# A change to a kernel

A Trainium2 kernel in raw Bass. Each change is traced through the code before it is run; then its result is given, and at the end why.

## The inputs

From the reference program:

~~~python
kernel_name = 'mk_vit_tower_cls_d2_tok_img768_r4_21bc3a'
~~~

The reference program's inputs, by name, type and shape:

~~~text
x: float32 [8, 224, 224, 3]
cls_tok: float32 [1, 1, 192]
L0_tok_W0: float32 [192, 192]
L0_tok_b0: float32 [192]
L0_tok_W1: float32 [768, 192]
L0_tok_b1: float32 [192]
L0_tok_W2: float32 [3072, 192]
L0_tok_b2: float32 [192]
L0_attn_W_qkv: float32 [192, 576]
L0_attn_b_qkv: float32 [576]
L0_ffn_gate_weight: float32 [16, 192]
L0_ffn_Wg: float32 [16, 768, 192]
L0_ffn_Wu: float32 [16, 768, 192]
L0_ffn_Wd: float32 [16, 192, 768]
L0_ffn_Ws_g: float32 [384, 192]
L0_ffn_Ws_u: float32 [384, 192]
L0_ffn_Ws_d: float32 [192, 384]
L1_attn_Wq: float32 [192, 192]
L1_attn_Wkv: float32 [192, 192]
L1_attn_Wo_ctx: float32 [192, 192]
L1_attn_bo_ctx: float32 [192]
L1_attn_Wo_lat: float32 [192, 192]
L1_attn_bo_lat: float32 [192]
L1_attn_ln_g: float32 [16]
L1_attn_ln_b: float32 [16]
L1_ffn_w_router: float32 [8, 192]
L1_ffn_expert_bias: float32 [8]
L1_ffn_Wg: float32 [8, 384, 192]
L1_ffn_Wu: float32 [8, 384, 192]
L1_ffn_Wd: float32 [8, 192, 384]
L1_ffn_sg: float32 [384, 192]
L1_ffn_su: float32 [384, 192]
L1_ffn_sd: float32 [192, 384]
~~~

## The kernel

This version passes the check below. Parts that the changes do not touch are left out, as marked.

~~~python
from contextlib import ExitStack
import numpy as np
import concourse.bass as bass
from concourse import mybir
F32 = mybir.dt.float32
BF16 = mybir.dt.bfloat16
I32 = mybir.dt.int32
U32 = mybir.dt.uint32
ALU = mybir.AluOpType
ACT = mybir.ActivationFunctionType
AX_X = mybir.AxisListType.X
B = 8
D = 192
DC, DP = 2, 96
SEQ = 1030
TOK = B * SEQ
T = 103
NC = SEQ // T
HB = B // 2
W4 = HB * T
EPS = 1e-5
ALPHA = float(np.float32(0.99))
PATCH = ((8, 784, 192), (16, 196, 768), (32, 49, 3072))
E0, F0, CAP = 16, 768, 1030
ES = [(t, min(128, CAP - 128 * t)) for t in range(-(-CAP // 128))]
ET = len(ES)
FS0 = 384
E1, F1 = 8, 384
# ... lines 29 to 34 stand in the diff
        return ctx.enter_context(nc.sbuf_tensor(name, shape, dt))
    def sem(name):
        sems.append(nc.alloc_semaphore(name))
        return sems[-1]
    def clear():
# ... lines 40 to 43 left out
def spread(row, partitions):
    return row.rearrange("(a n) -> a n", a=1).broadcast_to([partitions, row.shape[0]])
def phase_patches(nc, psum, inp, h0):
    with ExitStack() as ctx:
        sb, sem = names(ctx, nc)
# ... lines 49 to 51 left out
        bias = sb("tok_bias", [128, 3, 2, D])
# ... lines 53 to 130 left out
        def _(dve):
            with dve.Fori(0, PAIRS // 2) as i:
                for half in range(2):
                    done = i * (2 * NJ) + half * NJ
                    dve.wait_ge(rows_out[half], i * 96)
                    for j, (size, img, tiles) in enumerate(JOBS):
# ... lines 137 to 141 left out
                        dve.tensor_tensor(filled(size, half, img, tiles),
                                          psum[0:ROWS[size], j % 8, 0:n * D].rearrange("p (a d) -> p a d", a=n),
                                          bias[0:ROWS[size], size, 0:n, :], ALU.add).then_inc(rows_ready, 1)
        @block.scalar
        def _(act):
            for size in range(3):
                for k in range(2):
                    act.dma_start(bias[:, size, k, :], spread(inp[f"L0_tok_b{size}"], 128)).then_inc(weights_in, 16)
# ... lines 150 to 161 left out
                    for img in range(2):
                        rows = h_img[bass.ds(first + img, 1), :, :].rearrange("b n d -> (b n) d")
                        act.dma_start(rows[981:1030, :], o32[49 * img:49 * img + 49, half, :]).then_inc(rows_out[half], 16)
            for half in range(2):
                act.wait_ge(rows_out[half], PAIRS // 2 * 96)
# ... lines 167 to 191 stand in the diff
        mv = sb("ret_mv", [T, 2, B, 2])
        std = sb("ret_std", [T, 2, B])
# ... lines 194 to 219 stand in the diff
        def bank(k, rows, width):
            return psum[0:rows, k, 0:width]
# ... lines 222 to 237 stand in the diff
            def store(c):
                sp.wait_ge(h_ready, c * 4 + 4)
                for lanes in LANES:
                    sp.dma_start(chunk_rows(h1, c, D)[lanes], h_out[lanes]).then_inc(h_stored, 16)
                sp.wait_ge(x_ready, c * 8 + 8)
                for lanes in LANES:
                    sp.dma_start(chunk_rows(xg, c, D)[lanes], x_out[lanes]).then_inc(x_stored, 16)
            with sp.Fori(0, NC // 2 - 1) as i:
# ... lines 246 to 250 left out
                    store(c)
            for c in (NC - 2, NC - 1):
                store(c)
            sp.wait_ge(h_stored, 32 * NC)
# ... lines 255 to 274 stand in the diff
                    for m in range(DC):
                        for b in range(HB):
                            last = pe.transpose(psum[0:DP, 2 * g + m, b * T:(b + 1) * T],
                                                x_out[:, g * HB + b, m * DP:(m + 1) * DP], ident[0:T, 0:T])
                        last.then_inc(xT_full, 1)
            def chunk(c, after_first):
                pe.wait_ge(h_ready, c * 4)
                for g in range(2):
                    pe.wait_ge(xn_ready, c * 8 + (4 * g + 4))
                    for m in range(DC):
                        for b in range(HB):
                            last = pe.transpose(psum[0:DP, 2 * g + m, b * T:(b + 1) * T],
# ... lines 287 to 328 stand in the diff
                        at = slice(b * T, (b + 1) * T)
# ... lines 330 to 342 stand in the diff
            with pe.Fori(1, NC) as c:
                chunk(c, True)
            pe.wait_ge(h_ready, NC * 4)
# ... lines 346 to 356 stand in the diff
                        act.wait_ge(xT_full, c * 4 + (2 * g + m + 1))
                        act.activation(x1T[:, m, g * HB:(g + 1) * HB, bass.ds(c * T, T)],
# ... lines 359 to 393 stand in the diff
                last.then_inc(stats_ready[n], 1)
                dve.wait_ge(stats_ready[n], c + 1)
                dve.memset(pad[:], 0.0)
                for b in range(B):
                    last = dve.bn_aggr(mv[:, n, b, :], stats[:, n, b, :])
                last.then_inc(moments_ready[n], 1)
                dve.wait_ge(std_ready[n], c + 1)
                dve.reciprocal(rstd[:, n, :], std[:, n, :]).then_inc(rstd_ready[n], 1)
                dve.wait_ge(rstd_ready[n], c + 1)
                for b in range(B):
# ... lines 404 to 427 stand in the diff
                    dve.tensor_tensor(pT[:, g * W4:(g + 1) * W4], bank(g, T, W4), dmask[:], ALU.mult) \
                        .then_inc(p_ready, 1)
                dve.wait_ge(h_stored, c * 32)
                dve.wait_ge(x_ready, c * 8)
                for p in range(4):
                    dve.wait_ge(o_full, c * 4 + (p + 1))
                    dve.tensor_tensor(h_out[:, 2 * p:2 * p + 2, :],
                                      bank((2, 3, 0, 1)[p], T, 2 * D).rearrange("p (b d) -> p b d", b=2),
                                      h_in[:, half, 2 * p:2 * p + 2, :], ALU.add).then_inc(h_ready, 1)
# ... lines 437 to 443 stand in the diff
                dve.wait_ge(x_stored, c * 32)
                dve.wait_ge(xT_full, c * 4)
                dve.wait_ge(h_ready, c * 4 + 4)
                layernorm(1, c, h_out, x_out, x_ready)
            dve.wait_ge(h_loaded[0], 32)
            layernorm(0, 0, h_in[:, 0], xn, xn_ready)
            take_xnT(0)
            with dve.Fori(0, NC // 2 - 1) as i:
                for half in range(2):
                    chunk(i * 2 + half, i, half, True)
            chunk(NC - 2, NC // 2 - 1, 0, True)
            chunk(NC - 1, NC // 2 - 1, 1, False)
def phase_route(nc, psum, inp, h1, xg, x1T, y, ids):
# ... lines 457 to 459 left out
    GT = W4 // T
    ROUND = 1.5 * 2.0 ** 23
    assert 2 * LOOPS * W4 == TOK and NC == LOOPS
    with ExitStack() as ctx:
        sb, sem = names(ctx, nc)
        gate = sb("rt_gate", [DP, DC, E0])
        gpad = sb("rt_gpad", [DP, DC, B, 128])
        same = sb("rt_same", [128, 128])
        before = sb("rt_before", [128, 128])
        ident = sb("rt_ident", [128, 128])
# ... lines 470 to 489 left out
        small = sb("rt_small", [128, 8])
# ... lines 491 to 506 left out
        consts_in, consts_ready = sem("rt_consts_in"), sem("rt_consts_ready")
# ... lines 508 to 518 left out
        g_full, u_full = sem("sh_g_full"), sem("sh_u_full")
# ... lines 520 to 529 left out
        def _(sp):
            for dst, src in ((gate[:], inp["gateT"].rearrange("(c p) e -> p c e", c=DC)),
# ... lines 532 to 536 left out
                sp.dma_start(dst, src).then_inc(consts_in, 16)
# ... lines 538 to 548 left out
        def _(pool):
# ... lines 550 to 558 left out
            pool.wait_ge(scores_out, 32 * NC)
# ... lines 560 to 577 left out
        def _(pe):
            pe.wait_ge(consts_in, 16 * 9)
# ... lines 580 to 600 left out
            def sums(n, weights, rhs, bank):
                pe.wait_ge(step, n)
                pe.matmul(psum[:, bank, 0:1], weights[:], rhs, start=True, stop=True).then_inc(sums_full, 1)
# ... lines 604 to 634 left out
        def shared_silu(act, j):
            for f in range(FC):
                act.wait_ge(g_full, j * FC + (f + 1))
                act.wait_ge(hT_ready, j * FC + (f - 1)) if f else act.wait_ge(hT_ready, j * FC)
                act.activation(silu[:, f % 2, :], psum[:, 2 * (f % 2), 0:W4], ACT.Silu).then_inc(silu_ready, 1)
        @block.scalar
        def _(act):
            for s, n in enumerate((W4, W4, SEQ - 2 * W4)):
                act.wait_ge(logits_full, s + 1)
                act.activation(score[:, s * W4:s * W4 + n], psum[:, s, 0:n], ACT.Sigmoid).then_inc(score_ready, 1)
            with act.Fori(0, LOOPS) as j:
                shared_silu(act, j)
            for n, dst in enumerate((hiT, loT, scT)):
                for s, c0 in enumerate(range(0, NC, 4)):
                    w = min(4, NC - c0)
                    act.wait_ge(turned, 3 * n + s + 1)
                    act.activation(dst[:, c0:c0 + w, :], psum[0:T, s, 0:w * 128].rearrange("p (c n) -> p c n", c=w),
                                   ACT.Identity).then_inc(turned_out, 1)
# ... lines 653 to 670 left out
        def _(dve):
# ... lines 672 to 675 left out
            dve.wait_ge(consts_in, 16 * 9)
# ... lines 677 to 743 left out
            with dve.Fori(0, NC) as c:
# ... lines 745 to 747 left out
                dve.tensor_tensor(hit[:], hi_c.unsqueeze(2).to_broadcast([T, 128, ET]),
                                  iota_hi[:].unsqueeze(1).to_broadcast([T, 128, ET]), ALU.is_equal).then_inc(hit_ready, 1)
# ... lines 750 to 773 left out
def phase_experts(nc, psum, inp, xg, y, ids):
# ... lines 775 to 780 left out
    NP = len(PAIRS)
    with ExitStack() as ctx:
        sb, sem = names(ctx, nc)
        ident = sb("ex_ident", [128, 128])
# ... lines 785 to 790 left out
        to = sb("ex_to", [128, 2, ET], I32)
# ... lines 792 to 802 left out
        xT_full, xT_ready = sem("ex_xT_full"), sem("ex_xT_ready")
        g_full, u_full = sem("ex_g_full"), sem("ex_u_full")
# ... lines 805 to 811 left out
        def _(sp):
            sp.dma_start(ident[:], inp["ident"]).then_inc(ident_in, 16)
            with sp.Fori(0, E0 // 2) as i:
                for half in range(2):
                    e = i * 2 + half
                    sp.wait_ge(used[half], i)
                    for dst, src, at in ((wg, "e0_gT", 0), (wu, "e0_uT", 64)):
                        w = inp[src][bass.ds(e, 1)].rearrange("a k n -> k (a n)")
                        sp.dma_start(dst[:, half, :], w[0:128]).then_inc(weights_in[half], 16)
# ... lines 821 to 868 left out
        def turn(pe, e, half, n):
            at, width = CUTS[n]
            for m in range(DC):
                j = n * DC + m
                if j < 2:
                    pe.wait_ge(xT_ready, e * G2)
                else:
                    pe.wait_ge(xT_ready, e * G2 + (j - 1))
# ... lines 877 to 882 left out
        def _(pe):
            def up(e, half):
                for n, (at, width) in enumerate(CUTS):
                    pe.wait_ge(xT_ready, e * G2 + DC * (n + 1))
                    for f in range(FC):
# ... lines 888 to 905 left out
                        g.then_inc(g_full, 1)
# ... lines 907 to 938 left out
        def _(act):
            with act.Fori(0, E0) as e:
                for n, (at, width) in enumerate(CUTS):
                    for f in range(FC):
                        j = n * FC + f
                        act.wait_ge(g_full, e * UP + (j + 1))
# ... lines 945 to 948 left out
        def _(dve):
# ... lines 950 to 953 left out
            def take_rows(e, n):
                at, width = CUTS[n]
                for m in range(DC):
                    dve.wait_ge(xT_full, e * G2 + (n * DC + m + 1))
                    if m == 0:
                        dve.tensor_copy(xT[:, 0, at:at + width], psum[:, 6, 0:width]).then_inc(xT_ready, 1)
                    else:
                        dve.tensor_copy(xT[0:64, 1, at:at + width], psum[64:128, 7, 0:width])
                        dve.tensor_copy(xT[64:128, 1, at:at + width], psum[64:128, 7, 0:width]).then_inc(xT_ready, 1)
# ... lines 963 to 1000 left out
KT = 8
REST = SEQ - KT * 128
TILES = [(t, 128 * t, 128) for t in range(KT)] + [(KT, KT * 128, REST)]
HV = 32
# ... lines 1005 to 1011 left out
        last = dve.bn_stats(stats[0:n, t, :], rows[0:n, t, :])
# ... lines 1013 to 1016 left out
        last = dve.bn_aggr(mv[0:n, t, :], stats[0:n, t, :])
# ... lines 1018 to 1024 left out
def phase_heads(nc, psum, inp, y, qk_parts, v_rows):
# ... lines 1026 to 1029 left out
    with ExitStack() as ctx:
        sb, sem = names(ctx, nc)
        w = sb("hd_w", [DP, DC, NQ])
        ident = sb("hd_ident", [128, 128])
# ... lines 1034 to 1037 left out
        eps = sb("hd_eps", [128, 1])
        rows = sb("hd_rows", [128, KT + 1, D])
        xn = sb("hd_xn", [128, KT + 1, D])
        xnT = sb("hd_xnT", [DP, DC, SEQ])
# ... lines 1042 to 1059 left out
        consts_in, set_up = sem("hd_consts_in"), sem("hd_set_up")
        rows_in = sem("hd_rows_in")
        ln = [sem(f"hd_{n}") for n in ("stats_ready", "moments_ready", "std_ready", "rstd_ready")]
        xn_ready = sem("hd_xn_ready")
        xT_full, xT_ready = sem("hd_xT_full"), sem("hd_xT_ready")
# ... lines 1065 to 1070 left out
        v_step, v_ready = sem("hd_v_step"), sem("hd_v_ready")
        sq_ready, vstd_ready = sem("hd_sq_ready"), sem("hd_vstd_ready")
        parts_out, v_stored = sem("hd_parts_out"), sem("hd_v_stored")
        NT = KT + 1
# ... lines 1075 to 1079 left out
        def _(sp):
            for dst, src in ((w[:, :, 0:D], inp["L1_attn_Wq"].rearrange("(c p) n -> p c n", c=DC)),
# ... lines 1082 to 1087 left out
                sp.dma_start(dst, src).then_inc(consts_in, 16)
            sp.wait_ge(set_up, 7)
            def load(b):
                src = image(y, b)
                sp.dma_start(rows[:, 0:KT, :], src[0:KT * 128].rearrange("(t p) d -> p t d", p=128)).then_inc(rows_in, 16)
                sp.dma_start(rows[0:REST, KT, :], src[KT * 128:SEQ]).then_inc(rows_in, 16)
            def store(b):
                sp.wait_ge(p3_ready, b * NB_R + NB_R)
                sp.dma_start(qk_parts[bass.ds(b, 1)].rearrange("b s c p n -> p (b s) c n"), parts[:]).then_inc(parts_out, 16)
                sp.wait_ge(v_ready, b * 2 + 2)
                dst = image(v_rows, b)
# ... lines 1099 to 1103 left out
            with sp.Fori(0, B - 1) as b:
                sp.wait_ge(xn_ready, b * NT + NT)
# ... lines 1106 to 1111 left out
        def _(pool):
            pool.memset(eps[:], EPS).then_inc(set_up, 1)
# ... lines 1114 to 1169 left out
        def _(act):
# ... lines 1171 to 1175 left out
            def root(b):
                act.wait_ge(ln[1], b + 1)
                act.activation(std[:], mv[:, :, 1], ACT.Sqrt, bias=eps[:]).then_inc(ln[2], 1)
# ... lines 1179 to 1256 left out
def phase_attend(nc, psum, inp, qk_parts, v_rows, o_parts):
    R6 = 6 * DH
    RM = R6 + 3
    QH = 4
# ... lines 1261 to 1268 left out
    RING = 3
    LAT_OUT, LAT_MAX, TURN = 9, 11, 13
    AHEAD = 12
    with ExitStack() as ctx:
        sb, sem = names(ctx, nc)
        identb = sb("at_identb", [128, 128], BF16)
        ident = sb("at_ident", [128, 128])
# ... lines 1276 to 1279 left out
        PL = sb("at_pl", [128, QH * 256])
# ... lines 1281 to 1287 left out
        none = sb("at_none", [1, 3])
# ... lines 1289 to 1292 left out
        s_full, s_free = sem("at_s_full"), sem("at_s_free")
        m_step = sem("at_m_step")
        st_full, exp_ready = sem("at_st_full"), sem("at_exp_ready")
# ... lines 1296 to 1309 left out
        PRO = CT * QH + 3 + (NB - AHEAD) * 2
# ... lines 1311 to 1323 left out
        def _(sp):
# ... lines 1325 to 1336 left out
            def load_values(b, u):
                src = image(v_rows, b)[:, u * QH * HV:(u + 1) * QH * HV]
# ... lines 1339 to 1364 left out
        def _(pool):
# ... lines 1366 to 1375 left out
            def store(b, u, g, jobs):
                pool.wait_ge(s_free, jobs)
                pool.wait_ge(o_ready, 2 * g + 2)
                dst = o_parts[bass.ds(b, 1), u].rearrange("b p n -> (b p) n")
# ... lines 1380 to 1389 left out
        def _(pe):
# ... lines 1391 to 1413 left out
            def latent_values(u, g, base, n):
                pe.wait_ge(s_free, base + (n + 1))
                pe.wait_ge(exp_ready, g * ST_N + (EXP0 + QH * CT + LATS))
                bank = 3 + 2 * ((PRO + n) % 2)
# ... lines 1418 to 1527 left out
        def _(dve):
# ... lines 1529 to 1551 left out
            def rows_out(base, n):
                dve.wait_ge(s_full, base + (n + 1))
                bank = psum[:, 3 + 2 * ((PRO + n) % 2), :]
# ... lines 1555 to 1586 left out
GS = WS // 128
PAD = WS
# ... lines 1589 to 1593 left out
def phase_project(nc, psum, inp, o_parts, recips, h2, h3, x3T, logits, xg):
    NT = len(TC)
# ... lines 1596 to 1600 left out
    with ExitStack() as ctx:
        sb, sem = names(ctx, nc)
        wo = sb("pr_wo", [128, 2, QUADS, D])
        bias = sb("pr_bias", [128, 2, D])
        ident = sb("pr_ident", [128, 128])
        router = sb("pr_router", [DP, DC, E1])
        eps = sb("pr_eps", [128, 1])
# ... lines 1608 to 1611 left out
        on = sb("pr_on", [128, QUADS, SEQ])
# ... lines 1613 to 1615 left out
        xn = sb("pr_xn", [128, NT, D])
# ... lines 1617 to 1622 left out
        zeroed, consts_in = sem("pr_zeroed"), sem("pr_consts_in")
# ... lines 1624 to 1629 left out
        xn_ready, xT_full, xT_ready, xT_kept = sem("pr_xn_ready"), sem("pr_xT_full"), sem("pr_xT_ready"), sem("pr_xT_kept")
# ... lines 1631 to 1637 left out
        def _(sp):
# ... lines 1639 to 1643 left out
            with sp.Fori(0, B // 2) as i:
                for half in range(2):
# ... lines 1646 to 1650 left out
                    for j in range(4):
                        src = recips.rearrange("b (q j) n -> b j q n", j=4)[bass.ds(b, 1), j]
# ... lines 1653 to 1683 left out
        def _(pe):
# ... lines 1685 to 1694 left out
            def turn(b):
                for m in range(DC):
                    for s, (at, w) in enumerate(CUTS):
# ... lines 1698 to 1700 left out
                        pe.wait_ge(xn_ready, b * NT + (tiles[-1][0] + 1))
# ... lines 1702 to 1705 left out
                pe.wait_ge(xT_ready, b * NX + NX)
# ... lines 1707 to 1722 left out
        def _(act):
            act.wait_ge(zeroed, 6)
            for n, name in enumerate(("ctx", "lat")):
                heads = inp[f"L1_attn_Wo_{name}"].rearrange("(q j d) n -> j d q n", j=4, d=DH)
                for j in range(4):
                    act.dma_start(wo[32 * j:32 * j + DH, n, :, :], heads[j]).then_inc(consts_in, 16)
                act.dma_start(bias[:, n, :], spread(inp[f"L1_attn_bo_{name}"], 128)).then_inc(consts_in, 16)
            for dst, src in ((ident[:], inp["ident"]), (router[:], inp["routerT"].rearrange("(c p) e -> p c e", c=DC))):
                act.dma_start(dst, src).then_inc(consts_in, 16)
            tiles_logits = logits.rearrange("p (t b) e -> p t b e", b=B)
            with act.Fori(0, B) as b:
                act.wait_ge(h3_ready, b * NJ + NJ)
                for dst, src in by_tiles(image(h3, b), hout):
                    act.dma_start(dst, src).then_inc(h3_stored, 16)
                act.wait_ge(ln[1], b + 1)
                act.activation(std[:], mv[:, :, 1], ACT.Sqrt, bias=eps[:]).then_inc(ln[2], 1)
                act.wait_ge(xn_ready, b * NT + NT)
                for dst, src in by_tiles(image(xg[PAD:PAD + TOK, 0:D], b), xn):
                    act.dma_start(dst, src).then_inc(x3_stored, 16)
                act.wait_ge(xT_kept, b)
                act.wait_ge(l_full, b)
                for m in range(DC):
                    for s, (at, w) in enumerate(CUTS):
                        k = m * len(CUTS) + s
                        act.wait_ge(xT_full, b * NX + (k + 1))
                        act.activation(xT[:, m, at:at + w], psum[0:DP, 5 + k % 2, 0:w], ACT.Identity).then_inc(xT_ready, 1)
# ... lines 1749 to 1756 left out
        def _(dve):
# ... lines 1758 to 1761 left out
            def image_steps(b, i, half, following):
                dve.wait_ge(h3_stored, b * 48)
                dve.wait_ge(xn_ready, b * NT)
# ... lines 1765 to 1780 left out
            dve.wait_ge(consts_in, CONSTS)
# ... lines 1782 to 1787 left out
def phase_dispatch(nc, psum, inp, h3, x3T, logits, y, xg, ids, chunk_expert, chunk_hot):
    N = NTC * B
    NP = B * E1
# ... lines 1791 to 1796 left out
    with ExitStack() as ctx:
        sb, sem = names(ctx, nc)
        ident = sb("di_ident", [128, 128])
        ebias = sb("di_ebias", [128, E1])
        order = sb("di_order", [128, E1])
        before = sb("di_before", [NP, NP])
        same = sb("di_same", [NP, NP])
# ... lines 1804 to 1821 left out
        small = sb("di_small", [NP, 8])
# ... lines 1823 to 1844 left out
        zeroed, consts_in, tables = sem("di_zeroed"), sem("di_consts_in"), sem("di_tables")
# ... lines 1846 to 1854 left out
        g_full, u_full = sem("di_g_full"), sem("di_u_full")
# ... lines 1856 to 1864 left out
        def _(sp):
            for dst, src in ((ident[:], inp["ident"]), (ebias[:], spread(inp["L1_ffn_expert_bias"], 128)),
# ... lines 1867 to 1872 left out
                sp.dma_start(dst, src).then_inc(consts_in, 16)
# ... lines 1874 to 1920 left out
        def _(pe):
            pe.wait_ge(consts_in, CONSTS)
# ... lines 1923 to 1932 left out
            pe.matmul(psum[0:NP, 4, 0:1], lower[:], small[:, 3:4], start=True, stop=True).then_inc(sums, 1)
# ... lines 1934 to 1953 left out
        def _(act):
            act.wait_ge(exp_in, 1)
            act.activation(expd[:], pick[:], ACT.Exp).then_inc(exp_ready, 1)
            with act.Fori(0, B) as b:
                for s, (at, w) in enumerate(CUTS):
                    for f in range(FC):
                        j = s * FC + f
                        act.wait_ge(g_full, b * UP + (j + 1))
# ... lines 1962 to 1964 left out
        def _(dve):
# ... lines 1966 to 1973 left out
            dve.wait_ge(consts_in, CONSTS)
# ... lines 1975 to 2066 left out
            with dve.Fori(0, B) as b:
# ... lines 2068 to 2070 left out
                dve.tensor_tensor(hit[:], here(hi).to_broadcast([128, NK, NSL]),
                                  iota_hi[:].unsqueeze(1).to_broadcast([128, NK, NSL]), ALU.is_equal).then_inc(hit_ready, 1)
# ... lines 2073 to 2106 left out
def phase_mixture(nc, psum, inp, xg, y, ids, chunk_expert, chunk_hot):
# ... lines 2108 to 2110 left out
    NP = len(PAIRS)
    RING = 3
    TURNS = NCH // RING
    assert TURNS * RING == NCH
    with ExitStack() as ctx:
        sb, sem = names(ctx, nc)
        ident = sb("mx_ident", [128, 128])
# ... lines 2118 to 2123 left out
        to = sb("mx_to", [128, RING, GS], I32)
# ... lines 2125 to 2136 left out
        xT_full, xT_ready = sem("mx_xT_full"), sem("mx_xT_ready")
        g_full, u_full = sem("mx_g_full"), sem("mx_u_full")
# ... lines 2139 to 2145 left out
        def _(sp):
            sp.dma_start(ident[:], inp["ident"]).then_inc(ident_in, 16)
            with sp.Fori(0, TURNS) as i:
                for r in range(RING):
# ... lines 2150 to 2153 left out
                    for dst, src, at in ((wg, "e1_gT", 0), (wu, "e1_uT", 64)):
                        w = inp[src][bass.ds(e, 1)].rearrange("a k n -> k (a n)")
                        sp.dma_start(dst[:, r, :], w[0:128]).then_inc(weights_in[r], 16)
# ... lines 2157 to 2160 left out
        def _(pool):
# ... lines 2162 to 2175 left out
            def scatter(c, r):
                pool.tensor_copy(to[:, r, :], ids[:, bass.ds(c * GS, GS)]).then_inc(to_ready, 1)
# ... lines 2178 to 2202 left out
        def _(pe):
            def turn(c, r):
                pe.wait_ge(xT_ready, c * DC)
# ... lines 2206 to 2212 left out
            def up(c, r, odd):
                pe.wait_ge(xT_ready, c * DC + DC)
                for f in range(FC):
# ... lines 2216 to 2233 left out
                    g.then_inc(g_full, 1)
# ... lines 2235 to 2261 left out
        def _(act):
            with act.Fori(0, TURNS) as i:
                for r in range(RING):
                    c = i * RING + r
                    for f in range(FC):
                        s = (f + r) % 2
                        act.wait_ge(g_full, c * FC + (f + 1))
# ... lines 2269 to 2271 left out
        def _(dve):
            def take_rows(c, r, n_gathered):
# ... lines 2274 to 2280 left out
                for m in range(DC):
                    dve.wait_ge(xT_full, c * DC + (m + 1))
                    if m == 0:
                        dve.tensor_copy(xT[:, 0, :], psum[:, 6, 0:WS]).then_inc(xT_ready, 1)
                    else:
                        dve.tensor_copy(xT[0:64, 1, :], psum[64:128, 7, 0:WS])
                        dve.tensor_copy(xT[64:128, 1, :], psum[64:128, 7, 0:WS]).then_inc(xT_ready, 1)
# ... lines 2288 to 2317 left out
def build(nc, inp, out):
# ... lines 2319 to 2323 left out
    v_rows = nc.dram_tensor("v_rows", (TOK, HEADS * HV), F32, kind="Internal").ap()
    o_parts = nc.dram_tensor("o_parts", (B, QUADS, 128, SEQ), F32, kind="Internal").ap()
    recips = nc.dram_tensor("recips", (B, HEADS, SEQ), F32, kind="Internal").ap()
    h3 = nc.dram_tensor("h3_rows", (TOK, D), F32, kind="Internal").ap()
    h4 = nc.dram_tensor("h4_rows", (PAD + TOK, D), F32, kind="Internal").ap()
    xg3 = nc.dram_tensor("x3_rows", (PAD + TOK, D + E1), F32, kind="Internal").ap()
    with ExitStack() as ctx:
        psum = ctx.enter_context(nc.psum_tensor("psum", [128, 8, 512], F32))
# ... lines 2332 to 2348 left out
def phase_output(nc, h4, out):
    with ExitStack() as ctx:
        _, sem = names(ctx, nc)
# ... lines 2352 to 2354 left out
        def _(sp):
            src, dst = h4[PAD:PAD + TOK].rearrange("(b n) d -> b (n d)", b=B), out.rearrange("b n d -> b (n d)")
            for b in range(B):
                sp.dma_start(dst[b:b + 1].rearrange("a (p n) -> (a p) n", p=80), src[b:b + 1].rearrange("a (p n) -> (a p) n", p=80)) \
                    .then_inc(out_stored, 16)
            sp.wait_ge(out_stored, 16 * B)
def prepare(inputs):
    a = {n: np.ascontiguousarray(v) for n, v in inputs.items()}
    x = a.pop("x")
    for side, n, k in PATCH:
        g = 224 // side
        a[f"x{side}"] = np.ascontiguousarray(
            x.reshape(B, g, side, g, side, 3).transpose(2, 4, 5, 0, 1, 3).reshape(k, B, n))
    a["ident"] = np.eye(128, dtype=np.float32)
# ... lines 2369 to 2375 stand in the diff
    a["rt_same"] = same.astype(np.float32)
    a["rt_before"] = (same & (p[:, None] // E0 < p[None, :] // E0)).astype(np.float32)
    a["rt_iota"] = np.tile(np.concatenate([np.arange(1, 129), np.arange(ET), p // E0 * NC]), (T, 1)).astype(np.float32)
    a["rt_row"] = np.arange(T, dtype=np.float32)[:, None]
    flip = lambda w: np.ascontiguousarray(np.swapaxes(w, -1, -2))
    a["gateT"] = flip(a.pop("L0_ffn_gate_weight"))
    for new, old in (("sh_gT", "L0_ffn_Ws_g"), ("sh_uT", "L0_ffn_Ws_u"), ("sh_dT", "L0_ffn_Ws_d"),
# ... lines 2383 to 2385 left out
        a[new] = flip(a.pop(old))
    inv = (np.float32(1.0) / np.float32(10000.0) ** (np.arange(0, DH, 2, dtype=np.float32) / np.float32(DH)))
    f = np.arange((KT + 1) * 128, dtype=np.float32)[:, None] * inv[None, :].astype(np.float32)
    c, s = np.cos(f), np.sin(f)
    both = lambda l, r: np.concatenate([np.tile(np.concatenate([l, r], 1), (1, HEADS)) * np.float32(DH ** -0.5),
                                        np.tile(np.concatenate([l, r], 1), (1, HEADS))], 1).astype(np.float32)
    a["rope_cos"], a["rope_sin"] = both(c, c), both(-s, s)
    a["mix_order"] = np.tile(np.arange(E1, 0, -1), (128, 1)).astype(np.float32)
    p = np.arange(B * E1)
    image_of, expert_of = p // E1, p % E1
    a["di_before"] = ((expert_of[:, None] == expert_of) & (image_of[:, None] < image_of)).astype(np.float32)
    a["di_same"] = (expert_of[:, None] == expert_of).astype(np.float32)
    a["di_lower"] = ((image_of[:, None] == 0) & (expert_of[:, None] < expert_of)).astype(np.float32)
    a["di_firsts"] = np.tile((image_of == 0).astype(np.float32)[:, None], (1, 128))
    a["di_chunks"] = np.tile(np.arange(NCH, dtype=np.float32), (B * E1, 1))
    a["di_iotas"] = np.tile(np.concatenate([np.arange(128), np.arange(NSL)]).astype(np.float32), (128, 1))
    start = np.array([[b * SEQ + at for _, at, _ in TC] for b in range(B)])
    start = np.tile(start[:, None, :], (1, 2, 1)).reshape(-1)
    lane = np.arange(128)
    a["di_codes"] = np.stack([np.tile(start // 128 + 1, (128, 1)), start % 128 + lane[:, None]], 1).astype(np.float32)
    a["di_padrow"] = (np.arange(NSL) % GS * 128 + lane[:, None] - (PAD - 128.0)).astype(np.float32)
# ... lines 2407 to 2412 left out
    inp = {n: nc.dram_tensor(f"in_{n}", a.shape, mybir.dt.from_np(a.dtype), kind="ExternalInput").ap()
           for n, a in arrays.items()}
# ... lines 2415 to 2418 left out
~~~

## The check

Each version is built for the chip and then run in the instruction-level simulator with its race detector on. The run must end, and the outputs must be finite and agree with the reference within bounds. A version can fail by a data race, a semaphore race, a deadlock, NaN or inf, wrong values, a read of memory that it has not written, or a refusal by the build. The simulator fills memory that was never written with NaN and refuses most reads of bytes that still belong to an earlier tile.

## Change 1, to the kernel above

~~~diff
--- before.py
+++ after.py
@@ -29,6 +29,7 @@
 HEADS, DH, LAT = 12, 16, 32
 CTX = SEQ - LAT
 LANES = (slice(0, 96), slice(96, T))
+DR = DP + 1
 def names(ctx, nc):
     sems = []
     def sb(name, shape, dt=F32):
@@ -167,25 +168,24 @@
 def phase_retention(nc, psum, inp, h0, h1, xg, x1T):
     with ExitStack() as ctx:
         sb, sem = names(ctx, nc)
-        wqkv = sb("ret_wqkv", [DP, DC, 3 * D])
-        bqk = sb("ret_bqk", [DP, 2, DC])
-        brow = sb("ret_brow", [T, 2 * D])
-        bkd = sb("ret_bkd", [T, D])
+        wqT = sb("ret_wqT", [DP, DC, DC * DR])
+        wkT = sb("ret_wkT", [DP, DC, DC * DR])
+        wv = sb("ret_wv", [DR, DC, D])
+        A = sb("ret_a", [DR, DC, DC * DR])
         dmask = sb("ret_dmask", [T, W4])
-        qdec = sb("ret_qdec", [DP, W4])
+        qdec = sb("ret_qdec", [DR, W4])
         kdec = sb("ret_kdec", [T, 1])
         ident = sb("ret_ident", [128, 128])
         eps = sb("ret_eps", [128, 1])
         h_in = sb("ret_h_in", [T, 2, B, D])
         xn = sb("ret_xn", [T, B, D])
-        xnT = sb("ret_xnT", [DP, DC, B * T])
-        qT = sb("ret_qT", [DP, DC, B * T])
-        qsT = sb("ret_qsT", [DP, DC, B * T])
-        kT = sb("ret_kT", [DP, DC, B * T])
-        kd = sb("ret_kd", [T, B, D])
+        xd = sb("ret_xd", [T, B, DC, DR])
+        xnT = sb("ret_xnT", [DR, DC, B * T])
+        gT = sb("ret_gT", [DR, DC, B * T])
+        gsT = sb("ret_gsT", [DR, DC, B * T])
         v = sb("ret_v", [T, B, D])
         pT = sb("ret_pT", [T, B * T])
-        state = sb("ret_state", [DP, B, DC, D])
+        state = sb("ret_state", [DR, B, DC, D])
         h_out = sb("ret_h_out", [T, B, D])
         x_out = sb("ret_x_out", [T, B, D])
         stats = sb("ret_stats", [T, 2, B, 6])
@@ -194,26 +194,27 @@
         pad = sb("ret_pad", [T, 1])
         rstd = sb("ret_rstd", [T, 2, B])
         consts_in = sem("ret_consts_in")
-        eps_set = sem("ret_eps_set")
-        bkd_ready = sem("ret_bkd_ready")
-        state_zero = sem("ret_state_zero")
+        set_up = sem("ret_set_up")
+        a_full, a_ready = sem("ret_a_full"), sem("ret_a_ready")
+        decay_set = sem("ret_decay_set")
         h_loaded = [sem("ret_h_loaded0"), sem("ret_h_loaded1")]
         stats_ready = [sem(f"ret_stats_ready{k}") for k in range(2)]
         moments_ready = [sem(f"ret_moments_ready{k}") for k in range(2)]
         std_ready = [sem(f"ret_std_ready{k}") for k in range(2)]
         rstd_ready = [sem(f"ret_rstd_ready{k}") for k in range(2)]
-        xn_ready = sem("ret_xn_ready")
+        xn_ready, xd_ready = sem("ret_xn_ready"), sem("ret_xd_ready")
         xnT_full = sem("ret_xnT_full")
-        xnT_ready = sem("ret_xnT_ready")
-        q_full, q_ready, qs_ready = sem("ret_q_full"), sem("ret_q_ready"), sem("ret_qs_ready")
-        k_full, k_ready = sem("ret_k_full"), sem("ret_k_ready")
-        kv_full, kv_ready = sem("ret_kv_full"), sem("ret_kv_ready")
+        xnT_ready = [sem(f"ret_xnT_ready{m}") for m in range(DC)]
+        g_full, g_ready, gs_ready = sem("ret_g_full"), sem("ret_g_ready"), sem("ret_gs_ready")
+        v_full, v_ready = sem("ret_v_full"), sem("ret_v_ready")
         s_full, p_ready = sem("ret_s_full"), sem("ret_p_ready")
         o_full, h_ready = sem("ret_o_full"), sem("ret_h_ready")
         st_full, st_ready = sem("ret_st_full"), sem("ret_st_ready")
         x_ready = sem("ret_x_ready")
         xT_full, xT_ready = sem("ret_xT_full"), sem("ret_xT_ready")
         h_stored, x_stored = sem("ret_h_stored"), sem("ret_x_stored")
+        NCONST = 7
+        SETUP = 4
         def chunk_rows(dram, c, width):
             return dram.rearrange("(b c p) d -> c p b d", b=B, c=NC)[bass.ds(c, 1), :, :, 0:width] \
                 .rearrange("c p b d -> p (c b) d")
@@ -222,16 +223,12 @@
         block = ctx.enter_context(nc.Block())
         @block.sync
         def _(sp):
-            sp.dma_start(wqkv[:], inp["L0_attn_W_qkv"].rearrange("(c p) n -> p c n", c=DC)).then_inc(consts_in, 16)
-            sp.dma_start(dmask[:], inp["ret_dmask"]).then_inc(consts_in, 16)
-            sp.dma_start(qdec[:], inp["ret_qdec"]).then_inc(consts_in, 16)
-            sp.dma_start(kdec[:], inp["ret_kdec"]).then_inc(consts_in, 16)
-            sp.dma_start(ident[:], inp["ident"]).then_inc(consts_in, 16)
-            sp.dma_start(brow[:], spread(inp["L0_attn_b_qkv"][D:3 * D], T)).then_inc(consts_in, 16)
-            with nc.allow_non_contiguous_dma(reason="two small biases, features to partitions"):
-                for n in range(2):
-                    sp.dma_start(bqk[:, n, :], inp["L0_attn_b_qkv"][n * D:n * D + D].rearrange("(c p) -> p c", c=DC)) \
-                        .then_inc(consts_in, 16)
+            for dst, src in ((wqT[:], inp["ret_wqT"].rearrange("(c p) n -> p c n", c=DC)),
+                             (wkT[:], inp["ret_wkT"].rearrange("(c p) n -> p c n", c=DC)),
+                             (wv[:], inp["ret_wv"].rearrange("(c p) n -> p c n", c=DC)),
+                             (dmask[:], inp["ret_dmask"]), (qdec[:], inp["ret_qdec"]), (kdec[:], inp["ret_kdec"]),
+                             (ident[:], inp["ident"])):
+                sp.dma_start(dst, src).then_inc(consts_in, 16)
             for half in range(2):
                 for lanes in LANES:
                     sp.dma_start(h_in[lanes, half], chunk_rows(h0, half, D)[lanes]).then_inc(h_loaded[half], 16)
@@ -255,20 +252,35 @@
             sp.wait_ge(x_stored, 32 * NC)
         @block.gpsimd
         def _(pool):
-            pool.memset(eps[:], EPS).then_inc(eps_set, 1)
-            pool.memset(state[:], 0.0).then_inc(state_zero, 1)
-            pool.wait_ge(consts_in, 16 * 8)
+            pool.memset(eps[:], EPS).then_inc(set_up, 1)
+            pool.memset(state[:], 0.0).then_inc(set_up, 1)
+            pool.memset(xd[:], 0.0).then_inc(set_up, 1)
+            pool.wait_ge(set_up, 3)
+            pool.memset(xnT[DP:DR, :, :], 1.0).then_inc(set_up, 1)
+            pool.wait_ge(consts_in, 16 * NCONST)
+            pool.wait_ge(set_up, SETUP)
+            pool.wait_ge(decay_set, 1)
             with pool.Fori(0, NC) as c:
+                pool.wait_ge(xn_ready, c * 8 + 8)
+                pool.wait_ge(st_full, c * 8)
+                pool.tensor_tensor(xd[:, :, :, 0:DP], xn[:].rearrange("p b (c d) -> p b c d", c=DC),
+                                   kdec[:].unsqueeze(2).unsqueeze(3).to_broadcast([T, B, DC, DP]), ALU.mult) \
+                    .then_inc(xd_ready, 1)
                 for g in range(2):
                     for m in range(DC):
-                        pool.wait_ge(q_ready, c * 4 + (2 * g + m + 1))
+                        pool.wait_ge(g_ready, c * 4 + (2 * g + m + 1))
                         pool.wait_ge(o_full, c * 4)
-                        pool.tensor_tensor(qsT[:, m, g * W4:(g + 1) * W4], qT[:, m, g * W4:(g + 1) * W4],
-                                           qdec[:], ALU.mult).then_inc(qs_ready, 1)
+                        pool.tensor_tensor(gsT[:, m, g * W4:(g + 1) * W4], gT[:, m, g * W4:(g + 1) * W4],
+                                           qdec[:], ALU.mult).then_inc(gs_ready, 1)
         @block.tensor
         def _(pe):
-            pe.wait_ge(consts_in, 16 * 8)
-            pe.wait_ge(state_zero, 1)
+            pe.wait_ge(consts_in, 16 * NCONST)
+            pe.wait_ge(set_up, SETUP)
+            for m in range(DC):
+                for k in range(DC):
+                    last = pe.matmul(psum[0:DR, 4 + m, 0:DC * DR], wqT[:, k, m * DR:(m + 1) * DR], wkT[:, k, :],
+                                     start=(k == 0), stop=(k == 1))
+            last.then_inc(a_full, 1)
             def turn_x1(c):
                 for g in range(2):
                     pe.wait_ge(x_ready, c * 8 + (4 * g + 4))
@@ -287,42 +299,39 @@
                                                 xn[:, g * HB + b, m * DP:(m + 1) * DP], ident[0:T, 0:T])
                         last.then_inc(xnT_full, 1)
                 pe.wait_ge(st_ready, c * 8)
+                if not after_first:
+                    pe.wait_ge(a_ready, 1)
                 for g in range(2):
-                    pe.wait_ge(xnT_ready, c * 4 + (2 * g + 2))
+                    for m in range(DC):
+                        pe.wait_ge(xnT_ready[m], c * 2 + (g + 1))
                     for m in range(DC):
                         for k in range(DC):
-                            last = pe.matmul(bank(4 + 2 * g + m, DP, W4), wqkv[:, k, m * DP:(m + 1) * DP],
+                            last = pe.matmul(bank(4 + 2 * g + m, DR, W4), A[:, k, m * DR:(m + 1) * DR],
                                              xnT[:, k, g * W4:(g + 1) * W4], start=(k == 0), stop=(k == 1))
-                        last.then_inc(q_full, 1)
+                        last.then_inc(g_full, 1)
+                for p in range(4):
+                    pe.wait_ge(g_ready, c * 4 + (p + 1))
+                    for b in (2 * p, 2 * p + 1):
+                        for k in range(DC):
+                            last = pe.matmul(psum[0:T, 4 + p, (b % 2) * D:(b % 2 + 1) * D], xnT[:, k, b * T:(b + 1) * T],
+                                             wv[:, k, :], start=(k == 0), stop=(k == 1))
+                    last.then_inc(v_full, 1)
                 if after_first:
                     turn_x1(c - 1)
-                pe.wait_ge(xT_ready, c * 4)
                 for g in range(2):
-                    for m in range(DC):
-                        for k in range(DC):
-                            last = pe.matmul(bank(2 * g + m, DP, W4), wqkv[:, k, D + m * DP:D + (m + 1) * DP],
-                                             xnT[:, k, g * W4:(g + 1) * W4], start=(k == 0), stop=(k == 1))
-                        last.then_inc(k_full, 1)
-                for b in range(B):
-                    if b < 4:
-                        pe.wait_ge(q_ready, c * 4 + (b + 1))
-                    else:
-                        pe.wait_ge(kv_ready, c * 8 + (b - 3))
-                    for k in range(DC):
-                        last = pe.matmul(bank(4 + b % 4, T, 2 * D), xnT[:, k, b * T:(b + 1) * T],
-                                         wqkv[:, k, D:3 * D], start=(k == 0), stop=(k == 1))
-                    last.then_inc(kv_full, 1)
-                pe.wait_ge(k_ready, c * 4 + 4)
-                for g in range(2):
+                    if after_first:
+                        pe.wait_ge(xT_ready, (c - 1) * 4 + (g + 1))
                     for b in range(HB):
                         at = slice((g * HB + b) * T, (g * HB + b + 1) * T)
                         for k in range(DC):
-                            last = pe.matmul(psum[0:T, g, b * T:(b + 1) * T], kT[:, k, at], qT[:, k, at],
+                            last = pe.matmul(psum[0:T, g, b * T:(b + 1) * T], xnT[:, k, at], gT[:, k, at],
                                              start=(k == 0), stop=(k == 1))
                     last.then_inc(s_full, 1)
-                pe.wait_ge(qs_ready, c * 4 + 4)
-                pe.wait_ge(kv_ready, c * 8 + 8)
+                pe.wait_ge(gs_ready, c * 4 + 4)
+                pe.wait_ge(v_ready, c * 4 + 4)
                 pe.wait_ge(st_ready, c * 8)
+                if after_first:
+                    pe.wait_ge(xT_ready, (c - 1) * 4 + 4)
                 for p in range(4):
                     pe.wait_ge(p_ready, c * 2 + (1 if p < 2 else 2))
                     for b in (2 * p, 2 * p + 1):
@@ -330,13 +339,14 @@
                         o = psum[0:T, (2, 3, 0, 1)[p], (b % 2) * D:(b % 2 + 1) * D]
                         pe.matmul(o, pT[:, at], v[:, b, :], start=True, stop=False)
                         for k in range(DC):
-                            last = pe.matmul(o, qsT[:, k, at], state[:, b, k, :], start=False, stop=(k == 1))
+                            last = pe.matmul(o, gsT[:, k, at], state[:, b, k, :], start=False, stop=(k == 1))
                     last.then_inc(o_full, 1)
+                pe.wait_ge(xd_ready, c + 1)
                 for b in range(B):
                     if b >= 4:
                         pe.wait_ge(st_ready, c * 8 + (b - 3))
                     for k in range(DC):
-                        last = pe.matmul(psum[0:DP, 4 + b % 4, k * D:(k + 1) * D], kd[:, b, k * DP:(k + 1) * DP],
+                        last = pe.matmul(psum[0:DR, 4 + b % 4, k * D:(k + 1) * D], xd[:, b, k, :],
                                          v[:, b, :], start=True, stop=True)
                     last.then_inc(st_full, 1)
             chunk(0, False)
@@ -346,11 +356,28 @@
             turn_x1(NC - 1)
         @block.scalar
         def _(act):
-            act.wait_ge(eps_set, 1)
-            act.wait_ge(consts_in, 16 * 8)
+            act.wait_ge(set_up, SETUP)
+            act.wait_ge(a_full, 1)
+            act.activation(A[:], psum[0:DR, 4:6, 0:DC * DR], ACT.Identity).then_inc(a_ready, 1)
             def root(n, c):
                 act.wait_ge(moments_ready[n], c + 1)
                 act.activation(std[:, n, :], mv[:, n, :, 1], ACT.Sqrt, bias=eps[0:T, :]).then_inc(std_ready[n], 1)
+            def take_xnT(c):
+                act.wait_ge(s_full, c * 2)
+                for g in range(2):
+                    act.wait_ge(xnT_full, c * 4 + (2 * g + 2))
+                    act.activation(xnT[0:DP, 1, g * W4:(g + 1) * W4], bank(2 * g + 1, DP, W4), ACT.Identity) \
+                        .then_inc(xnT_ready[1], 1)
+            def take_g(c, g):
+                for m in range(DC):
+                    act.wait_ge(g_full, c * 4 + (2 * g + m + 1))
+                    act.activation(gT[:, m, g * W4:(g + 1) * W4], bank(4 + 2 * g + m, DR, W4), ACT.Identity) \
+                        .then_inc(g_ready, 1)
+            def take_v(c, pairs):
+                for p in pairs:
+                    act.wait_ge(v_full, c * 4 + (p + 1))
+                    act.activation(v[:, 2 * p:2 * p + 2, :], bank(4 + p, T, 2 * D).rearrange("p (b d) -> p b d", b=2),
+                                   ACT.Identity).then_inc(v_ready, 1)
             def x1_out(c):
                 for g in range(2):
                     for m in range(DC):
@@ -359,35 +386,33 @@
                                        bank(2 * g + m, DP, W4).rearrange("p (b t) -> p b t", b=HB),
                                        ACT.Identity).then_inc(xT_ready, 1)
             def chunk(c, after_first, before_last):
+                take_xnT(c)
                 act.wait_ge(s_full, c * 2)
-                act.wait_ge(qs_ready, c * 4)
-                for g in range(2):
-                    for m in range(DC):
-                        act.wait_ge(q_full, c * 4 + (2 * g + m + 1))
-                        act.activation(qT[:, m, g * W4:(g + 1) * W4], bank(4 + 2 * g + m, DP, W4), ACT.Identity,
-                                       bias=bqk[:, 0, m:m + 1]).then_inc(q_ready, 1)
+                act.wait_ge(gs_ready, c * 4)
+                take_g(c, 0)
+                if after_first:
+                    root(1, c - 1)
+                take_g(c, 1)
+                act.wait_ge(st_full, c * 8)
+                take_v(c, (0, 1))
+                if before_last:
+                    root(0, c + 1)
+                take_v(c, (2, 3))
                 if after_first:
                     x1_out(c - 1)
-                if before_last:
-                    root(0, c + 1)
-                for g in range(2):
-                    for m in range(DC):
-                        act.wait_ge(k_full, c * 4 + (2 * g + m + 1))
-                        act.activation(kT[:, m, g * W4:(g + 1) * W4], bank(2 * g + m, DP, W4), ACT.Identity,
-                                       bias=bqk[:, 1, m:m + 1]).then_inc(k_ready, 1)
-                root(1, c)
             root(0, 0)
             chunk(0, False, True)
             with act.Fori(1, NC - 1) as c:
                 chunk(c, True, True)
             chunk(NC - 1, True, False)
+            root(1, NC - 1)
             x1_out(NC - 1)
         @block.vector
         def _(dve):
-            dve.wait_ge(consts_in, 16 * 8)
-            dve.tensor_scalar(bkd[:], brow[:, 0:D], kdec[:, 0:1], None, ALU.mult).then_inc(bkd_ready, 1)
-            dve.wait_ge(bkd_ready, 1)
-            dve.wait_ge(state_zero, 1)
+            dve.wait_ge(consts_in, 16 * NCONST)
+            dve.wait_ge(set_up, SETUP)
+            dve.tensor_copy(xd[:, :, 0, DP:DR].rearrange("p b a -> p (b a)"), kdec[:].to_broadcast([T, B])) \
+                .then_inc(decay_set, 1)
             def layernorm(n, c, rows, out, ready):
                 for b in range(B):
                     last = dve.bn_stats(stats[:, n, b, :], rows[:, b, :])
@@ -404,24 +429,16 @@
                     dve.tensor_scalar(out[:, b, :], rows[:, b, :], mv[:, n, b, 0:1], rstd[:, n, b:b + 1],
                                       ALU.subtract, ALU.mult).then_inc(ready, 1)
             def take_xnT(c):
-                dve.wait_ge(kv_full, c * 8)
+                dve.wait_ge(s_full, c * 2)
                 for g in range(2):
-                    for m in range(DC):
-                        dve.wait_ge(xnT_full, c * 4 + (2 * g + m + 1))
-                        dve.tensor_copy(xnT[:, m, g * W4:(g + 1) * W4], bank(2 * g + m, DP, W4)) \
-                            .then_inc(xnT_ready, 1)
+                    dve.wait_ge(xnT_full, c * 4 + (2 * g + 1))
+                    dve.tensor_copy(xnT[0:DP, 0, g * W4:(g + 1) * W4], bank(2 * g, DP, W4)).then_inc(xnT_ready[0], 1)
             def chunk(c, i, half, before_last):
                 if before_last:
                     dve.wait_ge(h_loaded[1 - half], i * 32 + 32 * (1 + half))
                     dve.wait_ge(xnT_full, c * 4 + 4)
+                    dve.wait_ge(xd_ready, c + 1)
                     layernorm(0, c + 1, h_in[:, 1 - half], xn, xn_ready)
-                dve.wait_ge(st_full, c * 8)
-                for b in range(B):
-                    dve.wait_ge(kv_full, c * 8 + (b + 1))
-                    dve.scalar_tensor_tensor(out=kd[:, b, :], in0=psum[0:T, 4 + b % 4, 0:D], scalar=kdec[:, 0:1],
-                                             in1=bkd[:], op0=ALU.mult, op1=ALU.add)
-                    dve.tensor_tensor(v[:, b, :], psum[0:T, 4 + b % 4, D:2 * D], brow[:, D:2 * D],
-                                      ALU.add).then_inc(kv_ready, 1)
                 dve.wait_ge(o_full, c * 4)
                 for g in range(2):
                     dve.wait_ge(s_full, c * 2 + (g + 1))
@@ -437,7 +454,7 @@
                 for b in range(B):
                     dve.wait_ge(st_full, c * 8 + (b + 1))
                     dve.scalar_tensor_tensor(out=state[:, b, :, :], in0=state[:, b, :, :], scalar=ALPHA ** T,
-                                             in1=bank(4 + b % 4, DP, 2 * D).rearrange("p (c d) -> p c d", c=DC),
+                                             in1=bank(4 + b % 4, DR, 2 * D).rearrange("p (c d) -> p c d", c=DC),
                                              op0=ALU.mult, op1=ALU.add).then_inc(st_ready, 1)
                 if before_last:
                     take_xnT(c + 1)
@@ -2369,7 +2386,10 @@
     i = np.arange(T)
     mask = np.where(i[None, :] >= i[:, None], ALPHA ** (i[None, :] - i[:, None]).clip(0), 0.0) / np.sqrt(D)
     a["ret_dmask"] = np.tile(mask, (1, HB)).astype(np.float32)
-    a["ret_qdec"] = np.tile(ALPHA ** (i + 1) / np.sqrt(D), (DP, HB)).astype(np.float32)
+    a["ret_qdec"] = np.tile(ALPHA ** (i + 1) / np.sqrt(D), (DR, HB)).astype(np.float32)
+    wqkv, bqkv, none = a.pop("L0_attn_W_qkv"), a.pop("L0_attn_b_qkv")[None, :], np.zeros((1, 3 * D), np.float32)
+    w1 = np.concatenate([wqkv[0:DP], bqkv, wqkv[DP:D], none])
+    a["ret_wqT"], a["ret_wkT"], a["ret_wv"] = (np.ascontiguousarray(w) for w in (w1[:, 0:D].T, w1[:, D:2 * D].T, w1[:, 2 * D:]))
     a["ret_kdec"] = (ALPHA ** (T - 1.0 - i)).astype(np.float32)[:, None]
     p = np.arange(128)
     same = (p[:, None] % E0) == (p[None, :] % E0)
~~~

### Trace

**Step 1, the hunks in order.**
- `DR = DP + 1` is 97.
- Tiles: `wqkv, bqk, brow, bkd, qT, qsT, kT, kd` go. `wqT, wkT, wv, A, xd, gT, gsT` come. `xnT`, `state` and `qdec` grow to 97 partitions.
- Semaphores: `set_up, a_full, a_ready, decay_set, xd_ready, g_*, v_*` come, and `xnT_ready` becomes a pair. `NCONST = 7`, `SETUP = 4`.
- Sync: seven constant loads.
- Pool: four memsets, then `xd` and `gsT` per chunk.
- PE: A into banks 4 and 5, G and V into 4..7, S into 0 and 1, O into 2, 3, 0, 1, state products into 4..7.
- ACT: copies A, half of `xnT`, G and V; the roots move.
- DVE: decay column, half of `xnT`; the kd/v work goes.
- `prepare`: an augmented weight matrix, `ret_qdec` of 97 rows.

**Step 2, shapes and algebra.** `w1` has 96+1+96+1 = 194 rows by 576 columns. `w1[:, 0:D].T` is (192, 194), and `(c p) n -> p c n` gives [96, 2, 194], which is `wqT`. `ret_wv` is (194, 192) and gives [97, 2, 192]. A is `wqT[:, k, m*97:...]`.T @ `wkT`, so `A[p, m, n]` is the query row m·97+p dotted with key row n. G contracts the first index with x, so `gT[n, t]` is the key row n dotted with q_t. S = `xnT`.T @ `gT` is k_s·q_t, laid out [s, t], as `dmask` wants. The bias enters through row 96 of piece 0 and the ones row. Row 96 of piece 1 is the `none` row, so its ones multiply zeros. The algebra holds for V as well.

**Step 3, state.** `xd[:, b, k, :]`.T @ v gives 97 rows. Row 96 of piece 0 must be `kdec`, and DVE's `tensor_copy(xd[:, :, 0, DP:DR]...)` puts it there. Piece 1's row stays zero from the memset, and its g is zero as well. Pool rewrites only `0:DP`, so both columns survive every chunk. `gsT` times `state` is then the decayed q·k sum times v.

**Step 4, first writes.** Could any of the 97th rows be read unwritten? `pool.memset(xnT[DP:DR, :, :], 1.0)` is the fourth `set_up` increment, at start partition 96, and PE waits for `SETUP`. `gT` and A are written over all 97 rows from PSUM. `state` is zeroed whole, and `qdec` is loaded with 97 rows. `xd` is memset before DVE's wait on 4. Pool waits for `decay_set` before `xd_ready`, so PE sees the decay column too. Counts: seven DMAs give 112 = 16·7, and there are four Pool increments. ACT drops its `consts_in` wait, but it reads only `eps`, `mv` and PSUM; nothing is left uncovered.

**Step 5, operands.** The Pool multiply has free dims 8, 2, 96, and none of its operands is in PSUM. `kdec` is a broadcast with step 0. ACT reads `psum[0:DR, 4:6, 0:194]`; the Trainium skill's advanced-details page says one instruction may read several PSUM banks. Matmul outputs are at most 412 columns and stay in one bank. Two-input DVE instructions start at partition 0 on both sides. Space shrinks: three tiles of 1648 words become two, and the weights go from 1732 words to 1548. Semaphores: twelve go and twelve come.

**Step 6, banks 4..7.** A goes to banks 4 and 5, and `a_full` sits on the last matmul. G of chunk 0 waits for `a_ready`, which follows ACT's read. In chunk c, G starts after `st_ready >= 8c`, so DVE has read the previous products. V pair p writes bank 4+p after `g_ready >= 4c+p+1`; G number p (2g+m) was in that same bank. The products follow `v_ready >= 4c+4`. Product b=4 in bank 4 waits for `st_ready >= 8c+1`, the read of b=0. The two products of one bank each use `start=True`; could the second damage the first? The PSUM page says the flag clears bits over the bank, not data, and neither accumulates. V's two groups per bank run one after the other, so the first is finished.

**Step 7, banks 0..3.** Transposes of chunk c wait for `h_ready >= 4c`, so the O banks have been read. The x1 transposes of c-2 were read before O of c-1, by `xT_ready >= (c-2)*4 + 4`. `turn_x1(c - 1)` comes after all four `xnT_ready` waits of chunk c. S of group g in bank g waits for `xT_ready >= (c-1)*4 + g+1`; x1 copies 1 and 2 are banks 0 and 1, which match. O waits for the fourth copy. O pairs 2 and 3, in banks 0 and 1, wait for both `p_ready`. DVE takes banks 0 and 2 at `xnT_full` 4c+1 and 4c+3, and ACT takes 1 and 3 at 4c+2 and 4c+4: no shared bank.

**Step 8, SBUF reuse.** `xnT(c)`: both writers wait for `s_full >= 2c`. S of c-1 is PE's last reader, because V is issued ahead of S and matmuls complete in program order. `gT`: ACT waits for `s_full >= 2c` and for Pool's `gs_ready >= 4c`. `gsT`: `o_full >= 4c`. `v`: `st_full >= 8c` ahead of `take_v`. `xd`: the same wait on Pool. `xn` has a new reader, Pool; is the next layernorm held? `dve.wait_ge(xd_ready, c + 1)` stands before `layernorm(0, c + 1, ...)`. `state` is updated after `st_full`, which follows O on PE. All are ordered.

**Step 9, deadlock, first trip.** DVE's `layernorm(0,0)` needs ACT's `root(0,0)`, which is behind only A. PE transposes, DVE and ACT take the halves, G runs, ACT takes g. Pool makes `xd` (st_full 0) and then the four `gs`. V runs; ACT takes pairs 0 and 1, then reaches `root(0,1)`. DVE's chunk 0 begins with that layernorm, needing `h_loaded[1]` 32, `xnT_full` 4 and `xd_ready` 1. Pairs 2 and 3 follow, then S, P, O and the products.

**Step 10, middle trip.** `root(1, c-1)` now sits in ACT's chunk c, after `take_g(c, 0)`. Does DVE, stopped in `layernorm(1, c-1)`, hold something that `take_g(c, 0)` needs? G needs DVE's half of `xnT(c)`, and `take_xnT(c + 1)` stands in DVE's chunk ahead of `layernorm(1, c, ...)`. PE's transposes of c need h and xn, both earlier on DVE. So ACT reaches the root and DVE goes on to `x_ready` and its next layernorm. PE's V needs `g_ready` 3 and 4, taken right after the root. `turn_x1(c-1)` needs `x_ready`, already released. `x1_out(c-1)` follows `take_v`, whose V precedes `turn_x1` on PE. No cycle closes.

**Step 11, last trip.** Chunk 9 skips `root(0, 10)` and DVE skips both `c+1` parts. ACT's `root(1, 9)` follows `x1_out(8)`. `layernorm(1, 9)` waits for `xT_full >= 36`, given by `turn_x1(8)`. Then `turn_x1(9)` waits for `h_ready >= 40`, and `x1_out(9)` closes. The load lines 246 to 250 are not printed; nothing is assumed beyond DVE's order of h and x being unchanged.

**Step 12, semaphores.** Each counter is raised by one engine: `xnT_ready[0]` by DVE, `xnT_ready[1]` by ACT. With one shared counter the wait would have been ambiguous; the split prevents that. `set_up` is Pool's alone, and thresholds 3 and 4 need every earlier increment.

**Step 13, weighing.** No fault is found. The riskiest new access is Pool's read of `xn` against the next layernorm's write, and `dve.wait_ge(xd_ready, c + 1)` closes it. What remains is a builder objection to a view, or the regrouped arithmetic shifting a routing choice; both look small. The forecast is a pass.

Verdict before the run: it passes the check (chance of passing: 88 in 100).

### Result

The version passed the check. It also gave the right result on a Trainium2 chip.

## Why change 1 passed

A near version failed with a data race:

~~~text
RaceCondition: Serialization hazard (Pool instruction with Q7 core 6 writing SBUF partitions 96-111 then Pool instruction with Q7 core 0 writing SBUF partitions 96-111): the earlier instruction is Pool instruction #9 and engine Pool is only synchronized with Pool instructions through #6 when the current instruction issues; two Q7 cores both reading, or both writing, the same 16 SBUF partitions at the same time can corrupt data and hang the Pool engine (seen on trn2 hardware). Make the Pool engine wait for the earlier instruction's completion before it issues the current one.
Earlier instruction:
[cut]
~~~

From that version to this one:

~~~diff
--- before.py
+++ after.py
@@ -256,4 +256,5 @@
             pool.memset(state[:], 0.0).then_inc(set_up, 1)
             pool.memset(xd[:], 0.0).then_inc(set_up, 1)
+            pool.wait_ge(set_up, 3)
             pool.memset(xnT[DP:DR, :, :], 1.0).then_inc(set_up, 1)
             pool.wait_ge(consts_in, 16 * NCONST)
~~~

The easiest place to break was the row of ones. `pool.memset(xnT[DP:DR, :, :], 1.0)` is a Pool write that starts at partition 96 and covers one partition. By the settled rule, Q7 cores are counted from the operand's start partition, so core 0 does this write. The preceding `pool.memset(xd[:], 0.0)` starts at 0 and covers 103 partitions, so core 6 writes partitions 96 and up.

The GPSIMD page says consecutive Pool instructions are no barrier between cores, so both cores could be writing the same 16 partitions at once. The buffers differ; the hazard is the shared partitions. `pool.wait_ge(set_up, 3)` closes it: three increments mean that all three earlier memsets have completed.

The near version lacks exactly that line. Its message names core 6 writing partitions 96-111, then core 0 writing 96-111, with Pool synchronized only through #6 while the earlier instruction is #9. The later write is the `xnT` memset, the one Pool write of this phase that does not start at partition 0. All three earlier memsets reach partition 96; the message's instruction text, which would say which of them is #9, is cut.

The later Pool operands `xd`, `xn`, `kdec`, `gsT`, `gT` and `qdec` all start at partition 0, so there each core keeps its own partitions.

The trace in hindsight. The forecast was right, but the riskiest place was missed. Step 4 notes the memset "at start partition 96" and treats only whether the bytes are written; no step asks which Q7 core writes them or why `pool.wait_ge(set_up, 3)` stands there. Step 12 names threshold 3 only for counting. Step 13 ranks the read of `xn` as riskiest; that read is closed by the line quoted, but the near version failed elsewhere.

Step 5 is false at "twelve go and twelve come": eleven go, the single `xnT_ready` counted among them, and twelve come, its pair counted as two.

The pass settles, in the simulator and on the chip, the doubts over views and regrouped arithmetic in step 13. Step 11 rested on unprinted load lines.

To carry over. When a Pool instruction's operand starts at a partition other than 0, count Q7 cores from that start and check that a Pool wait or an explicit drain covers the completion of earlier Pool instructions in which a different core reads, or writes, the same 16 partitions as this one does, even in another buffer.
